# A change to a kernel

A Trainium2 kernel in raw Bass. Each change is traced through the code before it is run; then its result is given, and at the end why.

## The kernel

This version passes the check below. Parts that the changes do not touch are left out, as marked.

~~~python
import math
from contextlib import ExitStack
import concourse.bass as bass
from concourse import mybir
P = 128
ALU = mybir.AluOpType
ACT = mybir.ActivationFunctionType
F32 = mybir.dt.float32
F32R = mybir.dt.float32r
I32 = mybir.dt.int32
AX_X = mybir.AxisListType.X
HEAD_DIM = 32
HEADS_PER_GROUP = P // HEAD_DIM
TOK = 512
SUB = TOK // P
EPS = 1e-5
MASK_BIAS = -10000.0
class Memory:
    def __init__(self, nc, stack, phase):
        self.nc, self.stack, self.phase, self.sems = nc, stack, phase, []
# ... lines 21 to 24 left out
    def sbuf(self, name, shape, dtype=F32):
        return self.stack.enter_context(self.nc.sbuf_tensor(f"{self.phase}_{name}", shape, dtype))
    def psum(self, name, shape):
        return self.stack.enter_context(self.nc.psum_tensor(f"{self.phase}_{name}", shape, F32))
    def sem(self, name):
        self.sems.append(self.nc.alloc_semaphore(f"{self.phase}_{name}"))
        return self.sems[-1]
def wait_alone(eng, sem, value, passed):
    eng.wait_ge(sem, value)
    eng.sem_inc(passed, 1)
# ... lines 35 to 39 left out
def make_identity(nc, pool, identity, ident_done):
    nc.gpsimd.memset(identity[:], 0.0).then_inc(ident_done, 1)
    pool.wait_ge(ident_done, 1)
    nc.gpsimd.affine_select(out=identity[:], in_=identity[:], compare_op=ALU.not_equal, fill=1.0, base=0,
                            pattern=[[-1, P]], channel_multiplier=1).then_inc(ident_done, 1)
# ... lines 45 to 66 left out
        identity = m.sbuf("identity", [P, P])
# ... lines 68 to 90 left out
        turned = m.psum("turned", [P, n_turned, TOK])
# ... lines 92 to 96 left out
        ident_done = m.sem("ident_done")
        waits_passed = m.sem("waits_passed")
# ... lines 99 to 435 left out
    second = first = 0
# ... lines 437 to 440 left out
    sum_ready = {}
# ... lines 442 to 463 left out
        start, _, what = min(ready, key=lambda choice: choice[1]) if ready else min(choices)
# ... lines 465 to 489 left out
def attention_phase(nc, name, q_t, k_t, v, out, keys, tiles_per_stage, mask_rows=None):
    tokens = q_t.shape[2]
    batches = k_t.shape[2] // keys
    features = q_t.shape[1]
    groups_per_batch = features // P
    r_tiles = tiles_per_stage
    span = r_tiles * TOK
    stages_per_group = tokens // batches // span
    groups = batches * groups_per_batch
    stages = groups * stages_per_group
    heads = HEADS_PER_GROUP
    scale = 1.0 / math.sqrt(HEAD_DIM)
    masked = mask_rows is not None
    base = 3 * HEAD_DIM
    score_rows = base + (2 if masked else 0)
    exp_rows = score_rows + 2
    long = keys >= TOK
    n_k = -(-keys // P)
# ... lines 508 to 514 left out
        items = [(a, s, k0) for a in range(heads) for s in range(r_tiles * SUB) for k0 in range(0, keys, TOK)]
    else:
        items = [(a, s, 0) for a in range(heads) for s in range(0, r_tiles * SUB, 2)]
    parts = 1 if long else 2
    ring = 3 if long else 2
    n_items = len(items)
    per_head = n_items // heads
    n_reads = n_items + 1
    n_max = heads * r_tiles * SUB
    n_turned = n_max if n_max <= 32 else P
    p_slots = 8 if long else 4
# ... lines 526 to 530 left out
    n_sums = len(sum_ends)
    pool_ops = []
    for n, (a, b) in enumerate(sum_ends):
        pool_ops += [("pair", p) for p in range(a, b + 1)] + [("sum", n)] * (b > a)
    pair_slots = 4
# ... lines 536 to 546 left out
        at = 2 * sum_ends[p][1] + sum_lag
# ... lines 548 to 556 left out
    at = schedule.index(("first", n_parts - 1, 1))
    for _ in range(2):
# ... lines 559 to 564 left out
        at, (what, n, of) = schedule.index(after), job
# ... lines 566 to 573 left out
        last_sum = [job for job in schedule if job[0] == "add_up" and job[1] == (r + 1) * sums_per_tile - 1][0]
        of = last_sum[2]
# ... lines 576 to 583 left out
    tail += [(what, r, 0) for r in range(r_tiles) for what in ("take_weighted", "take_total", "divide")
             if (what, r, -1) in schedule]
# ... lines 586 to 589 left out
        what, number, of = job
# ... lines 591 to 600 left out
            if what == "second" and number == heads * (steps - n_k + tiles[-1]) + heads - 1:
                traffic.append((n, "k", j, of))
            if what == "weigh" and number == steps - n_k + tiles[-1]:
# ... lines 604 to 606 left out
    with ExitStack() as stack:
        m = Memory(nc, stack, name)
        k_move = m.sbuf("k_move", [P, heads, keys], F32R)
        k_hold = m.sbuf("k_hold", [P, heads, keys], F32R)
        q_hold = m.sbuf("q_hold", [P, heads, span], F32R)
        q_move = m.sbuf("q_move", [P, 2, heads, span], F32R)
        v_sb = m.sbuf("v_sb", [P, n_k, P])
        expo = m.sbuf("expo", [P, p_slots, heads, TOK])
        pair_sum = m.sbuf("pair_sum", [P, pair_slots, heads, TOK])
        ones = m.sbuf("ones", [P, HEAD_DIM])
        identity = m.sbuf("identity", [P, P])
        part_max = m.sbuf("part_max", [P, n_max, keys // TOK]) if long else None
        row_max = m.sbuf("row_max", [P, n_turned])
        max_high = m.sbuf("max_high", [n_max, P], F32R)
        max_low = m.sbuf("max_low", [n_max, P], F32R)
        sums = m.sbuf("sums", [P, TOK])
        inverse = m.sbuf("inverse", [P, TOK])
        unscaled = m.sbuf("unscaled", [P, TOK])
        mean = m.sbuf("mean", [P, 2, TOK])
        first = m.psum("first", [P, ring, TOK])
        second = m.psum("second", [P, ring, TOK])
        weighted = m.psum("weighted", [P, n_acc, TOK])
        total = m.psum("total", [P, n_acc, TOK])
        ident_done = m.sem("ident_done")
        first_constants = m.sem("first_constants")
        second_constants = m.sem("second_constants")
        k_move_loaded = [m.sem(f"k_move_loaded{h}") for h in range(len(head_sets))]
        k_hold_loaded = [m.sem(f"k_hold_loaded{j}") for j in range(len(sets))]
        v_loaded = [m.sem(f"v_loaded{j}") for j in range(len(sets))]
        q_hold_loaded = [m.sem(f"q_hold_loaded{h}") for h in range(len(head_sets))]
        q_move_loaded = m.sem("q_move_loaded")
        max_loaded = m.sem("max_loaded")
        first_done = m.sem("first_done")
        first_read = m.sem("first_read")
        row_max_done = m.sem("row_max_done")
        turned = m.sem("turned")
        max_high_done = m.sem("max_high_done")
        second_done = m.sem("second_done")
        exp_done = m.sem("exp_done")
        pool_done = m.sem("pool_done")
        weighted_done = m.sem("weighted_done")
        total_done = m.sem("total_done")
        sums_read = m.sem("sums_read")
        weighted_read = m.sem("weighted_read")
        inverse_done = m.sem("inverse_done")
        mean_done = m.sem("mean_done")
        out_stored = [m.sem(f"out_stored{u}") for u in range(2)]
        waits_passed = m.sem("waits_passed")
        def ge(eng, sem, value, alone=False):
            if isinstance(value, int) and value <= 0:
                return
            if alone and not isinstance(value, int):
                wait_alone(eng, sem, value, waits_passed)
            else:
                eng.wait_ge(sem, value)
        k_count = 16 * (3 + masked)
        n_constants = 2 + masked
        with nc.Block() as block:
            @block.sync
            def _(sp):
                def stacked(dst, src, parts, rows, cols, sem):
                    for j, part in enumerate(parts):
                        sp.dma_start(dst[j * HEAD_DIM:(j + 1) * HEAD_DIM].bitcast(F32),
                                     src[part, rows, cols].rearrange("(a d) t -> d a t", d=HEAD_DIM)).then_inc(sem, 16)
                def group_of(g):
                    return g // groups_per_batch, g % groups_per_batch
                def mask_of(b, n_heads, k0, n):
                    return mask_rows[b, :, k0:k0 + n].unsqueeze(1).to_broadcast([2, n_heads, n])
                def load_k_move(g, h):
                    b, group = group_of(g)
                    a, n = head_sets[h][0], len(head_sets[h])
                    stacked(k_move[:, a:a + n], k_t, (0, 0, 1), bass.ds(group * P + a * HEAD_DIM, n * HEAD_DIM),
                            bass.ds(b * keys, keys), k_move_loaded[h])
                    if masked:
                        sp.dma_start(k_move[base:base + 2, a:a + n].bitcast(F32), mask_of(b, n, 0, keys)).then_inc(
                            k_move_loaded[h], 16)
                def load_k_hold(g, j):
                    b, group = group_of(g)
                    k0, n = sets[j][0] * width, len(sets[j]) * width
                    stacked(k_hold[:, :, k0:k0 + n], k_t, (0, 0, 1), bass.ds(group * P, P),
                            bass.ds(b * keys + k0, n), k_hold_loaded[j])
                    if masked:
                        sp.dma_start(k_hold[base:base + 2, :, k0:k0 + n].bitcast(F32), mask_of(b, heads, k0, n)).then_inc(
                            k_hold_loaded[j], 16)
                def load_v(g, j):
                    b, group = group_of(g)
                    k0, n = sets[j][0], len(sets[j])
                    sp.dma_start(v_sb[0:width, k0:k0 + n],
                                 v[bass.ds(b * keys + k0 * width, n * width), bass.ds(group * P, P)]
                                 .rearrange("(k p) d -> p k d", p=width)).then_inc(v_loaded[j], 16)
                def query_slice(i, r=0, n=span):
                    b, group = group_of(i // stages_per_group)
                    return group, bass.ds(b * (tokens // batches) + (i % stages_per_group) * span + r * TOK, n)
                def load_q_hold(i, h):
                    group, cols = query_slice(i)
                    a, n = head_sets[h][0], len(head_sets[h])
                    stacked(q_hold[:, a:a + n], q_t, (0, 1, 0), bass.ds(group * P + a * HEAD_DIM, n * HEAD_DIM), cols,
                            q_hold_loaded[h])
                def load_q_move(i):
                    group, cols = query_slice(i)
                    stacked(q_move[:, i % 2], q_t, (0, 1, 0), bass.ds(group * P, P), cols, q_move_loaded)
                def load_max(i):
                    ge(sp, first_read, n_reads * (i + 1), alone=True)
                    for row, src in ((score_rows, max_high), (score_rows + 1, max_low)):
                        sp.dma_start(q_move[row:row + 1, i % 2].rearrange("o a (s t) -> o (a s) t", t=P).bitcast(F32),
                                     src[:].bitcast(F32)).then_inc(max_loaded, 16)
                def store_out(i, r):
                    n = i * r_tiles + r
                    ge(sp, mean_done, n + 1, alone=True)
                    group, cols = query_slice(i, r, TOK)
                    sp.dma_start(out[bass.ds(group * P, P), cols], mean[:, r % n_acc]).then_inc(out_stored[r % n_acc], 16)
                def stage(i, g, qt):
# ... lines 719 to 723 left out
                    after = (i + 2) // stages_per_group if isinstance(i, int) or stages_per_group == 1 else g + 1
# ... lines 725 to 778 left out
            def _(pool):
# ... lines 780 to 786 left out
                def add_pairs(i):
# ... lines 788 to 805 left out
            def _(pe):
                def first_pass(i, part):
                    n, half = part // parts, part % parts
                    a, s, k0 = items[n]
# ... lines 810 to 815 left out
                    if long:
                        mm = nc.tensor.matmul(first[:, n % ring],
# ... lines 818 to 820 left out
                    else:
                        mm = nc.tensor.matmul(first[:, n % ring, half * keys:(half + 1) * keys],
# ... lines 823 to 826 left out
                def turn_max(i):
                    ge(pe, row_max_done, i + 1)
                    nc.tensor.transpose(first[0:n_turned, 0, 0:P], row_max[:], identity[:]).then_inc(turned, 1)
                def second_pass(i, n):
# ... lines 831 to 839 left out
                    held = n - ring if n >= ring else (heads * steps - 1 - n) // ring * ring + n - heads * steps
# ... lines 841 to 844 left out
                def weigh(i, t):
# ... lines 846 to 853 left out
                    for a in range(heads):
                        cols = slice(a * HEAD_DIM, (a + 1) * HEAD_DIM)
                        mm = nc.tensor.matmul(weighted[cols, r % n_acc], v_sb[0:width, k, cols],
                                              expo[0:width, t % p_slots, a], start=k == 0, stop=k == n_k - 1)
                    mm.then_inc(weighted_done, 1)
                def add_up(i, p):
                    r, k = p // sums_per_tile, p % sums_per_tile
                    a, b = sum_ends[p]
                    op = pool_ops.index(("sum", p) if b > a else ("pair", a))
                    slot = a % pair_slots
                    if k == 0:
                        ge(pe, sums_read, i * r_tiles + r - n_acc + 1)
                    ge(pe, pool_done, len(pool_ops) * i + op + 1)
                    for a in range(heads):
                        cols = slice(a * HEAD_DIM, (a + 1) * HEAD_DIM)
                        mm = nc.tensor.matmul(total[cols, r % n_acc], ones[0:width], pair_sum[0:width, slot, a],
                                              start=k == 0, stop=k == sums_per_tile - 1)
                    mm.then_inc(total_done, 1)
# ... lines 872 to 901 left out
            def _(act):
                def exponential(i, n):
                    t, a = n // heads, n % heads
                    if a == 0:
                        ge(act, weighted_done, steps * i + t - p_slots + 1)
                        if t % 2 == 0:
                            last = (t - p_slots) // 2 % (r_tiles * pairs)
                            ge(act, pool_done,
                               len(pool_ops) * (i - (t < p_slots)) + pool_ops.index(("pair", last)) + 1)
                    ge(act, second_done, heads * steps * i + n + 1)
                    nc.scalar.activation(expo[0:width, t % p_slots, a], second[0:width, n % ring], ACT.Exp,
                                         scale=scale).then_inc(exp_done, 1)
                def take_weighted(i, r):
                    n = i * r_tiles + r
                    ge(act, weighted_done, steps * i + n_k * (r + 1))
                    ge(act, mean_done, n)
                    nc.scalar.activation(unscaled[:], weighted[:, r % n_acc], ACT.Copy).then_inc(weighted_read, 1)
# ... lines 919 to 938 left out
            def _(dve):
                if masked:
                    nc.vector.memset(q_hold[base:base + 2].bitcast(F32), 1.0).then_inc(first_constants, 1)
                nc.vector.memset(row_max[:], 0.0).then_inc(first_constants, 1)
                nc.vector.memset(ones[:], 1.0).then_inc(first_constants, 1)
                dve.wait_ge(first_constants, n_constants)
                def maxima(i, n):
                    a, s, k0 = items[n]
                    ge(dve, first_done, n_items * i + n + 1)
                    if long:
# ... lines 949 to 951 left out
                        nc.vector.tensor_reduce(part_max[:, a * r_tiles * SUB + s, k:k + 1], first[:, n % ring],
                                                AX_X, ALU.max).then_inc(first_read, 1)
                    else:
                        if n == 0:
                            ge(dve, turned, i)
                        at = a * r_tiles * SUB + s
                        nc.vector.tensor_reduce(
                            row_max[:, at:at + 2], first[:, n % ring, 0:2 * keys].rearrange("p (s k) -> p s k", k=keys),
                            AX_X, ALU.max).then_inc(first_read if n < n_items - 1 else row_max_done, 1)
                def split_max(i):
                    if long:
                        ge(dve, first_read, n_reads * i + n_items)
                        ge(dve, turned, i)
                        nc.vector.tensor_reduce(row_max[:, 0:n_max], part_max[:], AX_X, ALU.max).then_inc(row_max_done, 1)
                    ge(dve, max_loaded, 32 * i)
                    ge(dve, turned, i + 1)
                    nc.vector.tensor_copy(max_high[:], first[0:n_max, 0, 0:P]).then_inc(max_high_done, 1)
                    ge(dve, max_high_done, i + 1)
                    nc.vector.tensor_tensor(max_low[:], first[0:n_max, 0, 0:P], max_high[:].bitcast(F32),
                                            ALU.subtract).then_inc(first_read, 1 if long else 2)
                def divide(i, r, part):
                    n = i * r_tiles + r
                    if part < 2:
                        ge(dve, sums_read, n + 1)
                        ge(dve, mean_done, n)
                        cols = slice(part * (TOK // 2), (part + 1) * (TOK // 2))
                        nc.vector.reciprocal(inverse[:, cols], sums[:, cols]).then_inc(inverse_done, 1)
                    else:
                        u = r % n_acc
                        ge(dve, inverse_done, 2 * (n + 1))
                        ge(dve, weighted_read, n + 1)
                        ge(dve, out_stored[u], 16 * (i * (r_tiles // n_acc) + r // n_acc))
                        nc.vector.tensor_tensor(mean[:, u], unscaled[:], inverse[:], ALU.mult).then_inc(mean_done, 1)
                def stage(i, with_last, with_next):
                    pending = []
                    for what, n, of in schedule:
                        if of == -1 and not with_last or of == 1 and not with_next:
                            continue
                        if what == "first" and n % parts == parts - 1:
                            maxima(i + 1, n // parts)
                        elif what == "turn":
                            split_max(i + 1)
                        elif what == "divide":
                            pending += [(i + of, n, part) for part in range(3)]
                        if pending and (what == "second" and n % 2 == 1 or not with_next):
                            divide(*pending.pop(0))
                    for job in pending:
                        divide(*job)
                for n in range(n_items):
                    maxima(0, n)
                split_max(0)
                stage(0, False, True)
                with dve.Fori(1, stages - 1) as i:
                    stage(i, True, True)
                stage(stages - 1, True, False)
                for what, n, _ in tail:
# ... lines 1008 to 1013 stand in the diff
    chunks = dim // P
    pieces = next(n for n in range(-(-keys // P), keys) if keys % n == 0)
    piece = keys // pieces
    assert keys <= TOK
    with ExitStack() as stack:
        m = Memory(nc, stack, "context")
        raw = m.sbuf("raw", [P, 2, chunks, dim])
        w_high = m.sbuf("w_high", [P, 2, chunks, dim], F32R)
        w_low = m.sbuf("w_low", [P, 2, chunks, dim], F32R)
        c_raw = m.sbuf("c_raw", [P, chunks, keys])
        c_high = m.sbuf("c_high", [P, chunks, keys], F32R)
        c_low = m.sbuf("c_low", [P, chunks, keys], F32R)
        k_high = m.sbuf("k_high", [P, chunks, keys], F32R)
        k_low = m.sbuf("k_low", [P, chunks, keys], F32R)
        v_sb = m.sbuf("v_sb", [P, pieces, dim])
        mask_raw = m.sbuf("mask_raw", [batches, batch_keys], I32)
        bias = m.sbuf("bias", [batches, batch_keys])
        bias_high = m.sbuf("bias_high", [batches, batch_keys], F32R)
        bias_low = m.sbuf("bias_low", [batches, batch_keys], F32R)
        result = m.psum("result", [P, 4 + pieces, TOK])
# ... lines 1034 to 1043 left out
        with nc.Block() as block:
            @block.sync
            def _(sp):
# ... lines 1047 to 1051 left out
                for part, src in ((0, bias_high), (1, bias_low)):
                    sp.dma_start(mask_rows[:, part], src[:].bitcast(F32)).then_inc(stored, 16)
                for g in range(chunks):
                    sp.wait_ge(result_ready, g + 1)
                    for part, src in ((0, k_high), (1, k_low)):
                        sp.dma_start(k_t[part, g * P:(g + 1) * P, :], src[:, g].bitcast(F32)).then_inc(stored, 16)
                for n in range(pieces):
                    sp.wait_ge(result_ready, chunks + n + 1)
                    sp.dma_start(v[n * piece:(n + 1) * piece, :], v_sb[0:piece, n]).then_inc(stored, 16)
                sp.wait_ge(stored, 16 * (2 + 2 * chunks + pieces))
            @block.scalar
            def _(act):
                act.wait_ge(c_loaded, 16)
                nc.scalar.activation(c_high[:], c_raw[:], ACT.Copy).then_inc(high_done, 1)
                for k in range(2):
                    act.wait_ge(w_loaded[k], 16)
                    nc.scalar.activation(w_high[:, k], raw[:, k], ACT.Copy).then_inc(high_done, 1)
                for g in range(chunks):
                    act.wait_ge(product_done, g + 1)
                    nc.scalar.activation(k_high[:, g], result[:, g, 0:keys], ACT.Copy).then_inc(k_high_done, 1)
            @block.vector
            def _(dve):
                dve.wait_ge(high_done, 1)
                nc.vector.tensor_tensor(c_low[:], c_raw[:], c_high[:].bitcast(F32), ALU.subtract).then_inc(split_done, 1)
                for k in range(2):
                    dve.wait_ge(high_done, k + 2)
                    nc.vector.tensor_tensor(w_low[:, k], raw[:, k], w_high[:, k].bitcast(F32),
                                            ALU.subtract).then_inc(split_done, 1)
# ... lines 1080 to 1096 left out
            def _(pe):
                pe.wait_ge(split_done, 2)
                for g in range(chunks):
                    for c in range(chunks):
                        cols = slice(g * P, (g + 1) * P)
                        mm = product(nc, result[:, g, 0:keys], (w_high[:, 0, c, cols], w_low[:, 0, c, cols]),
# ... lines 1103 to 1105 left out
                for n in range(pieces):
                    for c in range(chunks):
                        cols = slice(n * piece, (n + 1) * piece)
                        mm = product(nc, result[0:piece, chunks + n], (c_high[:, c, cols], c_low[:, c, cols]),
                                     (w_high[:, 1, c], w_low[:, 1, c]), c == 0, c == chunks - 1)
                    mm.then_inc(product_done, 1)
def mlp_phase(nc, x_in, xn, w1, b1, w2, b2, out):
# ... lines 1113 to 1119 left out
    ring = 4
    slots = 2
    with ExitStack() as stack:
# ... lines 1123 to 1152 left out
        waits_passed = m.sem("waits_passed")
# ... lines 1154 to 1164 left out
        with nc.Block() as block:
            @block.sync
            def _(sp):
# ... lines 1168 to 1175 left out
                def load_set(k):
# ... lines 1177 to 1179 left out
                    if k % 2 == 0:
                        src = w1.rearrange("(c p) n -> p c n", p=P)[:, :, j * per_set * P:(j + 1) * per_set * P]
                    else:
                        src = w2.rearrange("(k p) n -> p k n", p=P)[:, j * per_set:(j + 1) * per_set]
# ... lines 1184 to 1206 left out
            def _(pe):
                def first_product(t, u, j):
# ... lines 1209 to 1214 left out
                    cols = slice(j % per_set * P, (j % per_set + 1) * P)
                    for c in range(chunks):
                        mm = product(nc, hidden_sum[:, j % ring],
# ... lines 1218 to 1220 left out
                def second_product(t, j):
# ... lines 1222 to 1224 left out
                    for s in range(SUB):
                        if j == 0 and not (isinstance(t, int) and t == 0):
                            pe.wait_ge(out_done, SUB * (t - 1) + s + 1)
                        cols = slice(s * P, (s + 1) * P)
                        mm = product(nc, out_sum[:, s], (h_high[:, j % slots, cols], h_low[:, j % slots, cols]),
# ... lines 1230 to 1243 left out
            def _(act):
# ... lines 1245 to 1250 left out
                def split_high(k):
                    act.wait_ge(w_loaded[k % 2], 16 * (k // 2 + 1))
                    to = w1_high if k % 2 == 0 else w2_high
                    nc.scalar.activation(to[:, k // 2], raw[:, k % 2], ACT.Copy).then_inc(w_high_done, 1)
# ... lines 1255 to 1264 left out
            def _(dve):
                def split_h(t, j):
# ... lines 1267 to 1271 left out
                    nc.vector.tensor_tensor(h_low[:, j % slots], h[:, j % 2], h_high[:, j % slots].bitcast(F32),
                                            ALU.subtract).then_inc(h_ready, 1)
                def add_bias(t, u):
                    dve.wait_ge(x_loaded[u], 16 * (t // 2 + 1))
                    for s in range(SUB):
                        nc.vector.tensor_tensor(x[:, u, s], x[:, u, s], b2_row[:], ALU.add).then_inc(bias_added, 1)
                def finish(t, u):
                    dve.wait_ge(h_used, steps * (t + 1))
                    dve.wait_ge(bias_added, SUB * (t + 1))
                    for s in range(SUB):
                        nc.vector.tensor_tensor(x[:, u, s], out_sum[:, s], x[:, u, s], ALU.add).then_inc(out_done, 1)
# ... lines 1283 to 1291 left out
                def split_low(k):
                    dve.wait_ge(w_high_done, k + 1)
                    high, low = (w1_high, w1_low) if k % 2 == 0 else (w2_high, w2_low)
                    nc.vector.tensor_tensor(low[:, k // 2], raw[:, k % 2], high[:, k // 2].bitcast(F32),
                                            ALU.subtract).then_inc(w_ready, 1)
                split_low(0)
                split_low(1)
                dve.wait_ge(bias_loaded, 32)
                in_pairs(dve, tile)
                finish(tiles - 1, 1)
def transformer_block(nc, x, ctx_t, mask, ln0_w, ln0_b, wq, wk, wv, sa_w, ln1_w, ln1_b, cq_w, ck_w, cv_w, ca_w,
                      ln2_w, ln2_b, fc1_w, fc1_b, fc2_w, fc2_b, out):
    tokens, dim = x.shape
    batches, batch_keys = mask.shape
    def scratch(name, shape):
        return nc.dram_tensor(name, shape, F32, kind="Internal").ap()
    q_t = scratch("q_t", [2, dim, tokens])
    k_t = scratch("k_t", [2, dim, tokens])
    v = scratch("v", [tokens, dim])
    self_t = scratch("self_t", [dim, tokens])
    x1 = scratch("x1", [tokens, dim])
    cq_t = scratch("cq_t", [2, dim, tokens])
    ck_t = scratch("ck_t", [2, dim, batches * batch_keys])
    cv = scratch("cv", [batches * batch_keys, dim])
    mask_rows = scratch("mask_rows", [batches, 2, batch_keys])
    cross_t = scratch("cross_t", [dim, tokens])
# ... lines 1318 to 1324 stand in the diff
    token_phase(nc, "late", x1, ln2_w, ln2_b, attn=cross_t, proj_w=ca_w, x_out=x2, xn_out=xn_t)
    mlp_phase(nc, x2, xn_t, fc1_w, fc1_b, fc2_w, fc2_b, out)
def kernel(**inputs):
    import numpy as np
    import concourse.bacc as bacc
    from concourse.bass_utils import run_bass_kernel_spmd
    def arr(name):
        return np.asarray(inputs[name])
    def turned(a):
        return np.ascontiguousarray(a.T)
    def columns(a):
        return np.ascontiguousarray(a.reshape(-1, P).T)
    x = arr("x")
    batches, length, dim = x.shape
    w = {k: arr(f"L0_xattn_{k}") for k in ("ln0_w", "ln0_b", "qkv_w", "sa_proj_w", "ln1_w", "ln1_b", "q_w", "k_w", "v_w",
                                           "ca_proj_w", "ln2_w", "ln2_b", "fc1_w", "fc1_b", "fc2_w", "fc2_b")}
    arrays = {
        "x": np.ascontiguousarray(x.reshape(batches * length, dim)),
        "ctx_t": turned(arr("ctx_1024").reshape(-1, dim)),
        "mask": np.ascontiguousarray(arr("mask_BxS2_ik0")),
# ... lines 1345 to 1360 left out
~~~

## The check

Each version is built for the chip and then run in the instruction-level simulator with its race detector on. The run must end, and the outputs must be finite and agree with the reference within bounds. A version can fail by a data race, a semaphore race, a deadlock, NaN or inf, wrong values, a read of memory that it has not written, or a refusal by the build. The simulator fills memory that was never written with NaN and refuses most reads of bytes that still belong to an earlier tile. The race detector takes semaphore waits and drains, with what follows from them, as order. Queue order serves between TensorE's matmuls and transposes, except in the row-tile case below; on another engine it does not order a compute instruction's write after an earlier compute instruction's read, whatever the distance. It also counts as data races, when nothing orders them, two engines on one PSUM bank and 32-partition quadrant, reads included; two matmuls from different row tiles of one tiling mode into one bank and quadrant; and two Pool instructions in which different Q7 cores both read or both write the same 16 partitions, the cores being counted from each operand's start partition. A wait on an engine's compute instruction covers its earlier compute instructions. Most reads of SBUF or PSUM bytes last written under another tensor's name are refused, padding included.

## Change 1, to the kernel above

~~~diff
--- before.py
+++ after.py
@@ -1008,6 +1008,418 @@
                     if what == "divide":
                         for part in range(3):
                             divide(stages - 1, n, part)
+def self_phase(nc, name, q_t, k_t, v, out, batches):
+    tokens, features = q_t.shape[2], q_t.shape[1]
+    keys = tokens // batches
+    heads = HEADS_PER_GROUP
+    groups_per_batch = features // P
+    stages_per_group = keys // TOK
+    groups = batches * groups_per_batch
+    stages = groups * stages_per_group
+    scale = 1.0 / math.sqrt(HEAD_DIM)
+    base = 3 * HEAD_DIM
+    exp_rows = base + 2
+    n_k = keys // P
+    n_items = heads * SUB * (keys // TOK)
+    per_head = n_items // heads
+    n_max = heads * SUB
+    n_reads = n_items + 1
+    n_seconds = heads * n_k
+    blocks = n_k // 2
+    per_block = 2 * heads
+    firsts_per_block = n_items // blocks
+    ahead = per_head
+    turn_after = 2
+    ring = 3
+    p_slots = 8
+    pair_slots = 4
+    pieces = 4
+    k_set = n_k // 4
+    pool_ops = [("pair", 0), ("pair", 1), ("pair", 2), ("merge", 1), ("pair", 3), ("pair", 4), ("pair", 5), ("merge", 4),
+                ("pair", 6), ("pair", 7)]
+    summed = [0, 1, 3, 4, 6, 7]
+    sum_ready = [pool_ops.index(("merge", p) if ("merge", p) in pool_ops else ("pair", p)) + 1 for p in summed]
+    n_sums = len(summed)
+    sums_after = {0: [(-1, 4)], 1: [(-1, 5)], 4: [(0, 0), (0, 1)], 5: [(0, 2)], 7: [(0, 3)]}
+    slot_sum = {0: [0, 3], 1: [1], 2: [1, 4], 3: [2, 5]}
+    items = [(a, s, k0) for a in range(heads) for s in range(SUB) for k0 in range(0, keys, TOK)]
+    in_ring = [0, 1] + [(n + turn_after) % ring for n in range(turn_after, n_items)]
+    turn_slot = turn_after % ring
+    def reads_until(i, n):
+        if n < turn_after:
+            return n_reads * i + n + (1 if isinstance(i, int) and i == 0 else 0)
+        return n_reads * i + n + 1
+    def reads_until_turned(i):
+        if isinstance(i, int) and i == stages - 1:
+            return n_reads * (i + 1)
+        return n_reads * (i + 1) + turn_after
+    def slot_free(i, slot, before):
+        earlier = [n for n in range(before) if in_ring[n] == slot]
+        turn = slot == turn_slot and before > turn_after
+        if not earlier or (turn and earlier[-1] < turn_after):
+            if turn:
+                return reads_until_turned(i - 1) if not (isinstance(i, int) and i == 0) else 0
+            if isinstance(i, int) and i == 0:
+                return 0
+            return reads_until(i - 1, [n for n in range(n_items) if in_ring[n] == slot][-1])
+        return reads_until(i, earlier[-1])
+    first_of = [[] for _ in range(blocks)]
+    for n in range(n_items):
+        at = n + ahead
+        first_of[n // firsts_per_block].append((1, at) if at < n_items else (2, at - n_items))
+    with ExitStack() as stack:
+        m = Memory(nc, stack, name)
+        k_move = m.sbuf("k_move", [P, heads, keys], F32R)
+        k_hold = m.sbuf("k_hold", [P, heads, keys], F32R)
+        q_hold = m.sbuf("q_hold", [P, heads, TOK], F32R)
+        q_move = m.sbuf("q_move", [P, 2, heads, TOK], F32R)
+        v_sb = m.sbuf("v_sb", [P, n_k, P])
+        expo = m.sbuf("expo", [P, p_slots, heads, TOK])
+        pair_sum = m.sbuf("pair_sum", [P, pair_slots, heads, TOK])
+        ones = m.sbuf("ones", [P, HEAD_DIM])
+        identity = m.sbuf("identity", [P, P])
+        part_max = m.sbuf("part_max", [P, n_max, keys // TOK])
+        row_max = m.sbuf("row_max", [P, n_max])
+        max_high = m.sbuf("max_high", [n_max, P], F32R)
+        max_low = m.sbuf("max_low", [n_max, P], F32R)
+        unscaled = m.sbuf("unscaled", [P, TOK])
+        mean = m.sbuf("mean", [P, TOK])
+        first = m.psum("first", [P, ring, TOK])
+        second = m.psum("second", [P, ring, TOK])
+        weighted = m.psum("weighted", [P, TOK])
+        total = m.psum("total", [P, TOK])
+        ident_done = m.sem("ident_done")
+        ones_done = m.sem("ones_done")
+        rows_set = m.sem("rows_set")
+        k_move_loaded = [m.sem(f"k_move_loaded{a}") for a in range(heads)]
+        k_hold_loaded = [m.sem(f"k_hold_loaded{j}") for j in range(4)]
+        v_loaded = [m.sem(f"v_loaded{j}") for j in range(4)]
+        q_hold_loaded = [m.sem(f"q_hold_loaded{a}") for a in range(heads)]
+        q_move_loaded = m.sem("q_move_loaded")
+        max_loaded = m.sem("max_loaded")
+        first_done = m.sem("first_done")
+        first_read = m.sem("first_read")
+        row_max_done = m.sem("row_max_done")
+        turned = m.sem("turned")
+        max_high_done = m.sem("max_high_done")
+        second_done = m.sem("second_done")
+        exp_done = m.sem("exp_done")
+        pool_done = m.sem("pool_done")
+        weighted_done = m.sem("weighted_done")
+        total_done = m.sem("total_done")
+        weighted_read = m.sem("weighted_read")
+        inverse_done = m.sem("inverse_done")
+        mean_done = m.sem("mean_done")
+        out_stored = m.sem("out_stored")
+        waits_passed = m.sem("waits_passed")
+        def ge(eng, sem, value, alone=False):
+            if isinstance(value, int) and value <= 0:
+                return
+            if alone and not isinstance(value, int):
+                wait_alone(eng, sem, value, waits_passed)
+            else:
+                eng.wait_ge(sem, value)
+        with nc.Block() as block:
+            @block.sync
+            def _(sp):
+                def stacked(dst, src, parts, rows, cols, sem):
+                    for j, part in enumerate(parts):
+                        sp.dma_start(dst[j * HEAD_DIM:(j + 1) * HEAD_DIM].bitcast(F32),
+                                     src[part, rows, cols].rearrange("(a d) t -> d a t", d=HEAD_DIM)).then_inc(sem, 16)
+                def group_of(g):
+                    return g // groups_per_batch, g % groups_per_batch
+                def load_k_move(g, a):
+                    b, group = group_of(g)
+                    stacked(k_move[:, a:a + 1], k_t, (0, 0, 1), bass.ds(group * P + a * HEAD_DIM, HEAD_DIM),
+                            bass.ds(b * keys, keys), k_move_loaded[a])
+                def load_k_hold(g, j):
+                    b, group = group_of(g)
+                    k0, n = j * k_set * P, k_set * P
+                    stacked(k_hold[:, :, k0:k0 + n], k_t, (0, 0, 1), bass.ds(group * P, P), bass.ds(b * keys + k0, n),
+                            k_hold_loaded[j])
+                def load_v(g, j):
+                    b, group = group_of(g)
+                    k0 = j * k_set
+                    sp.dma_start(v_sb[:, k0:k0 + k_set],
+                                 v[bass.ds(b * keys + k0 * P, k_set * P), bass.ds(group * P, P)]
+                                 .rearrange("(k p) d -> p k d", p=P)).then_inc(v_loaded[j], 16)
+                def query_slice(i):
+                    b, group = group_of(i // stages_per_group)
+                    return group, bass.ds(b * keys + (i % stages_per_group) * TOK, TOK)
+                def load_q_hold(i, a):
+                    group, cols = query_slice(i)
+                    stacked(q_hold[:, a:a + 1], q_t, (0, 1, 0), bass.ds(group * P + a * HEAD_DIM, HEAD_DIM), cols,
+                            q_hold_loaded[a])
+                def load_q_move(i):
+                    group, cols = query_slice(i)
+                    stacked(q_move[:, i % 2], q_t, (0, 1, 0), bass.ds(group * P, P), cols, q_move_loaded)
+                def load_max(i):
+                    ge(sp, first_read, reads_until_turned(i), alone=True)
+                    for row, src in ((base, max_high), (base + 1, max_low)):
+                        sp.dma_start(q_move[row:row + 1, i % 2].rearrange("o a (s t) -> o (a s) t", t=P).bitcast(F32),
+                                     src[:].bitcast(F32)).then_inc(max_loaded, 16)
+                def store_out(i):
+                    ge(sp, mean_done, i + 1, alone=True)
+                    group, cols = query_slice(i)
+                    sp.dma_start(out[bass.ds(group * P, P), cols], mean[:]).then_inc(out_stored, 16)
+                def period(i, g, qt):
+                    number = i if isinstance(i, int) else None
+                    has_next = number is None or number < stages - 1
+                    has_after = number is None or number < stages - 2
+                    new_next = (qt + 1) % stages_per_group == 0 and has_next
+                    new_after = (qt + 2) % stages_per_group == 0 and has_after
+                    after = (i + 2) // stages_per_group if number is not None else g + 1
+                    def heads_free(a):
+                        if has_after:
+                            ge(sp, first_done, n_items * (i + 1) + per_head * (a + 1), alone=True)
+                            load_q_hold(i + 2, a)
+                            if new_after:
+                                load_k_move(after, a)
+                    def k_free(j):
+                        if new_next:
+                            ge(sp, second_done, n_seconds * i + heads * k_set * (j + 1), alone=True)
+                            load_k_hold(g + 1, j)
+                    def v_free(j):
+                        if new_next:
+                            ge(sp, weighted_done, n_k * i + k_set * (j + 1), alone=True)
+                            load_v(g + 1, j)
+                    if has_next:
+                        ge(sp, second_done, n_seconds * i, alone=True)
+                        ge(sp, q_move_loaded, 48 * (i + 1), alone=True)
+                        load_q_move(i + 1)
+                    heads_free(0)
+                    if qt == 0 and number != 0:
+                        ge(sp, weighted_done, n_k * i, alone=True)
+                        load_v(g, 3)
+                    k_free(0)
+                    heads_free(1)
+                    v_free(0)
+                    if number != 0:
+                        store_out(i - 1)
+                    k_free(1)
+                    heads_free(2)
+                    v_free(1)
+                    k_free(2)
+                    heads_free(3)
+                    if has_next:
+                        load_max(i + 1)
+                    v_free(2)
+                    k_free(3)
+                for a in range(heads):
+                    load_q_hold(0, a)
+                    load_k_move(0, a)
+                load_q_move(0)
+                sp.wait_ge(rows_set, 1)
+                for j in range(4):
+                    load_k_hold(0, j)
+                    load_v(0, j)
+                for a in range(heads):
+                    sp.wait_ge(first_done, per_head * (a + 1))
+                    load_q_hold(1, a)
+                sp.wait_ge(rows_set, 3)
+                load_max(0)
+                for qt in range(stages_per_group):
+                    period(qt, 0, qt)
+                with sp.Fori(1, groups - 1) as g:
+                    for qt in range(stages_per_group):
+                        period(g * stages_per_group + qt, g, qt)
+                for qt in range(stages_per_group):
+                    period((groups - 1) * stages_per_group + qt, groups - 1, qt)
+                store_out(stages - 1)
+                sp.wait_ge(out_stored, 16 * stages)
+            @block.gpsimd
+            def _(pool):
+                make_identity(nc, pool, identity, ident_done)
+                pool.wait_ge(ident_done, 2)
+                nc.gpsimd.memset(k_hold[base:base + 2].bitcast(F32), -1.0).then_inc(rows_set, 1)
+                for u in range(2):
+                    pool.wait_ge(rows_set, u + 1)
+                    nc.gpsimd.memset(q_move[base:base + 2, u].bitcast(F32), 0.0).then_inc(rows_set, 1)
+                pool.wait_ge(rows_set, 3)
+                def add_pairs(i):
+                    for at, (what, p) in enumerate(pool_ops):
+                        if what == "pair":
+                            t = 2 * p
+                            ge(pool, exp_done, n_seconds * i + heads * (t + 2))
+                            before = [n for n in slot_sum[p % pair_slots] if summed[n] < p]
+                            if before:
+                                ge(pool, total_done, n_sums * i + before[-1] + 1)
+                            else:
+                                ge(pool, total_done, n_sums * (i - 1) + slot_sum[p % pair_slots][-1] + 1)
+                            nc.gpsimd.tensor_tensor(pair_sum[:, p % pair_slots], expo[:, t % p_slots],
+                                                    expo[:, (t + 1) % p_slots], ALU.add).then_inc(pool_done, 1)
+                        else:
+                            ge(pool, pool_done, len(pool_ops) * i + at)
+                            nc.gpsimd.tensor_tensor(pair_sum[:, p % pair_slots], pair_sum[:, p % pair_slots],
+                                                    pair_sum[:, (p + 1) % pair_slots], ALU.add).then_inc(pool_done, 1)
+                add_pairs(0)
+                with pool.Fori(1, stages) as i:
+                    add_pairs(i)
+            @block.tensor
+            def _(pe):
+                def first_pass(i, n):
+                    a, s, k0 = items[n]
+                    if n % per_head == 0:
+                        ge(pe, q_hold_loaded[a], 48 * (i + 1))
+                        ge(pe, k_move_loaded[a], 48 * (i // stages_per_group + 1))
+                    ge(pe, first_read, slot_free(i, in_ring[n], n))
+                    nc.tensor.matmul(first[:, in_ring[n]], q_hold[0:base, a, s * P:(s + 1) * P],
+                                     k_move[0:base, a, k0:k0 + TOK], start=True, stop=True).then_inc(first_done, 1)
+                def turn_max(i):
+                    ge(pe, first_read, slot_free(i + 1, turn_slot, turn_after))
+                    ge(pe, row_max_done, i + 1)
+                    nc.tensor.transpose(first[0:n_max, turn_slot, 0:P], row_max[:], identity[:]).then_inc(turned, 1)
+                def second_pass(i, n):
+                    t, a = n // heads, n % heads
+                    if a == 0 and t % k_set == 0:
+                        ge(pe, k_hold_loaded[t // k_set], 48 * (i // stages_per_group + 1))
+                    if n == 0:
+                        ge(pe, q_move_loaded, 48 * (i + 1))
+                        ge(pe, max_loaded, 32 * (i + 1))
+                    held = n - ring if n >= ring else (n_seconds - 1 - n) // ring * ring + n - n_seconds
+                    ge(pe, exp_done, n_seconds * i + held + 1)
+                    nc.tensor.matmul(second[:, n % ring], k_hold[0:exp_rows, a, t * P:(t + 1) * P],
+                                     q_move[0:exp_rows, i % 2, a], start=True, stop=True).then_inc(second_done, 1)
+                def weigh(i, t):
+                    if t % k_set == 0:
+                        ge(pe, v_loaded[t // k_set], 16 * (i // stages_per_group + 1))
+                    if t == 0:
+                        ge(pe, weighted_read, i)
+                    ge(pe, exp_done, n_seconds * i + heads * (t + 1))
+                    for a in range(heads):
+                        cols = slice(a * HEAD_DIM, (a + 1) * HEAD_DIM)
+                        mm = nc.tensor.matmul(weighted[cols], v_sb[:, t, cols], expo[:, t % p_slots, a],
+                                              start=t == 0, stop=t == n_k - 1)
+                    mm.then_inc(weighted_done, 1)
+                def add_up(i, n):
+                    if n == 0:
+                        ge(pe, mean_done, i)
+                    ge(pe, pool_done, len(pool_ops) * i + sum_ready[n])
+                    for a in range(heads):
+                        cols = slice(a * HEAD_DIM, (a + 1) * HEAD_DIM)
+                        mm = nc.tensor.matmul(total[cols], ones[:], pair_sum[:, summed[n] % pair_slots, a],
+                                              start=n == 0, stop=n == n_sums - 1)
+                    mm.then_inc(total_done, 1)
+                def batch(i, j, with_last, with_this):
+                    for t in (2 * j - 2, 2 * j - 1):
+                        if t >= 0 and with_this:
+                            weigh(i, t)
+                        if t < 0 and with_last:
+                            weigh(i - 1, t + n_k)
+                    for of, n in sums_after.get(j, ()):
+                        if with_this if of == 0 else with_last:
+                            add_up(i + of, n)
+                def period(i, with_last, with_next, with_after):
+                    for j in range(blocks):
+                        for at in range(per_block):
+                            of, n = first_of[j][at]
+                            if with_next if of == 1 else with_after:
+                                first_pass(i + of, n)
+                            if of == 2 and n == turn_after - 1 and with_next:
+                                turn_max(i + 1)
+                            second_pass(i, j * per_block + at)
+                        batch(i, j, with_last, True)
+                pe.wait_ge(ident_done, 2)
+                pe.wait_ge(ones_done, 1)
+                for n in range(n_items):
+                    first_pass(0, n)
+                for n in range(turn_after):
+                    first_pass(1, n)
+                turn_max(0)
+                for n in range(turn_after, ahead):
+                    first_pass(1, n)
+                pe.wait_ge(rows_set, 3)
+                period(0, False, True, True)
+                with pe.Fori(1, stages - 2) as i:
+                    period(i, True, True, True)
+                period(stages - 2, True, True, False)
+                period(stages - 1, True, False, False)
+                batch(stages, 0, True, False)
+                batch(stages, 1, True, False)
+            @block.scalar
+            def _(act):
+                def exponential(i, n):
+                    t, a = n // heads, n % heads
+                    if a == 0:
+                        ge(act, weighted_done, n_k * i + t - p_slots + 1)
+                        if t % 2 == 0:
+                            p = (t - p_slots) // 2 % blocks
+                            ge(act, pool_done, len(pool_ops) * (i - (t < p_slots)) + pool_ops.index(("pair", p)) + 1)
+                    ge(act, second_done, n_seconds * i + n + 1)
+                    nc.scalar.activation(expo[:, t % p_slots, a], second[:, n % ring], ACT.Exp, scale=scale).then_inc(
+                        exp_done, 1)
+                def take_weighted(i):
+                    ge(act, weighted_done, n_k * (i + 1))
+                    ge(act, mean_done, i)
+                    nc.scalar.activation(unscaled[:], weighted[:], ACT.Copy).then_inc(weighted_read, 1)
+                def period(i, with_last):
+                    for n in range(n_seconds):
+                        exponential(i, n)
+                        if n == per_block + 1 and with_last:
+                            take_weighted(i - 1)
+                period(0, False)
+                with act.Fori(1, stages) as i:
+                    period(i, True)
+                take_weighted(stages - 1)
+            @block.vector
+            def _(dve):
+                nc.vector.memset(ones[:], 1.0).then_inc(ones_done, 1)
+                def maxima(i, n):
+                    a, s, k0 = items[n]
+                    ge(dve, first_done, n_items * i + n + 1)
+                    if n == 0:
+                        ge(dve, row_max_done, i)
+                    k = k0 // TOK
+                    nc.vector.tensor_reduce(part_max[:, a * SUB + s, k:k + 1], first[:, in_ring[n]], AX_X,
+                                            ALU.max).then_inc(first_read, 1)
+                    if n == n_items - 1:
+                        ge(dve, first_read, reads_until(i, n))
+                        ge(dve, turned, i)
+                        nc.vector.tensor_reduce(row_max[:], part_max[:], AX_X, ALU.max).then_inc(row_max_done, 1)
+                def split_max(i):
+                    ge(dve, max_loaded, 32 * i)
+                    ge(dve, turned, i + 1)
+                    nc.vector.tensor_copy(max_high[:], first[0:n_max, turn_slot, 0:P]).then_inc(max_high_done, 1)
+                    ge(dve, max_high_done, i + 1)
+                    nc.vector.tensor_tensor(max_low[:], first[0:n_max, turn_slot, 0:P], max_high[:].bitcast(F32),
+                                            ALU.subtract).then_inc(first_read, 1)
+                def invert(i, part):
+                    if part == 0:
+                        ge(dve, total_done, n_sums * (i + 1))
+                    cols = slice(part * (TOK // pieces), (part + 1) * (TOK // pieces))
+                    nc.vector.reciprocal(total[:, cols], total[:, cols]).then_inc(inverse_done, 1)
+                def divide(i):
+                    ge(dve, inverse_done, pieces * (i + 1))
+                    ge(dve, weighted_read, i + 1)
+                    ge(dve, out_stored, 16 * i)
+                    nc.vector.tensor_tensor(mean[:], total[:], unscaled[:], ALU.mult).then_inc(mean_done, 1)
+                def period(i, with_last, with_next, with_after):
+                    for j in range(blocks):
+                        for at in range(per_block):
+                            of, n = first_of[j][at]
+                            if with_next if of == 1 else with_after:
+                                maxima(i + of, n)
+                            if of == 2 and n == turn_after - 1 and with_next:
+                                split_max(i + 1)
+                            if with_last and j == 2 and at % 2 == 1:
+                                invert(i - 1, at // 2)
+                            if with_last and j == 3 and at == 1:
+                                divide(i - 1)
+                for n in range(n_items):
+                    maxima(0, n)
+                for n in range(turn_after):
+                    maxima(1, n)
+                split_max(0)
+                for n in range(turn_after, ahead):
+                    maxima(1, n)
+                period(0, False, True, True)
+                with dve.Fori(1, stages - 2) as i:
+                    period(i, True, True, True)
+                period(stages - 2, True, True, False)
+                period(stages - 1, True, False, False)
+                for part in range(pieces):
+                    invert(stages - 1, part)
+                divide(stages - 1)
 def context_phase(nc, ctx_t, mask, k_w, v_w, k_t, v, mask_rows):
     dim, keys = ctx_t.shape
     batches, batch_keys = mask.shape
@@ -1318,7 +1730,7 @@
     x2 = scratch("x2", [tokens, dim])
     xn_t = scratch("xn_t", [2, dim, tokens])
     token_phase(nc, "qkv", x, ln0_w, ln0_b, v_w=wv, v_out=v, qk=[(wq, q_t), (wk, k_t)])
-    attention_phase(nc, "self", q_t, k_t, v, self_t, tokens // batches, 1)
+    self_phase(nc, "self", q_t, k_t, v, self_t, batches)
     context_phase(nc, ctx_t, mask, ck_w, cv_w, ck_t, cv, mask_rows)
     token_phase(nc, "mid", x, ln1_w, ln1_b, attn=self_t, proj_w=sa_w, x_out=x1, qk=[(cq_w, cq_t)])
     attention_phase(nc, "cross", cq_t, ck_t, cv, cross_t, batch_keys, 4, mask_rows)
~~~

### Trace

1. The diff, in order.
 - Hunk 1 adds `self_phase`: its own tables (`pool_ops`, `summed`, `slot_sum`, `sums_after`, `in_ring`), SBUF and PSUM tensors, about thirty semaphores and five engine programs.
 - Hunk 2 replaces the self call of `attention_phase` with `self_phase(nc, "self", q_t, k_t, v, self_t, batches)`. The cross call stays.

2. Sizes. `pool_ops` names pairs 0 to 7 and `sums_after` reaches block 7, so the tables fit `blocks` = 8, `n_k` = 16, `keys` = 2048. Then `n_items` = 64, `per_head` = 16, `n_seconds` = 64, `per_block` = 8, `n_reads` = 65 and `n_sums` = 6.

3. Space. In bytes per partition:
 - `k_move`, `k_hold` and `pair_sum` take 32768 each.
 - `expo` takes 65536, `q_move` 16384, `q_hold` and `v_sb` 8192 each.
 - The small tensors take 6080.
 The total is 202688, against roughly 212992 usable by the Trainium skill's SBUF page. PSUM is 3 + 3 + 1 + 1 = 8 banks, which is all of them. Both fit.

4. The ring of `first`. `in_ring` gives n=0 slot 0, n=1 slot 1, n=2 slot 1, n=3 slot 2, n=4 slot 0, and n=61, 62, 63 slots 0, 1, 2; the turn uses slot 2. Does n=3 overwrite the turned maxima? `slot_free(1, 2, 3)` has no earlier item and `turn` is true, so it waits for `reads_until_turned(0)` = 67. DVE increments `first_read` to 64 over stage 0, to 66 with items 0 and 1 of stage 1, and to 67 with `split_max(0)`. The numbers agree. For a middle stage, (2,0) makes 130, (2,1) makes 131 and `split_max(1)` 132, and the function gives 65*2+2 = 132. For the last stage no later items come first, so 65*stages is right. The turn itself waits for `reads_until(i, 63)`, 64 at stage 0. This ring closes.

5. Constants. `ones` is written by DVE and PE waits on `ones_done`. Rows 96 and 97 of `k_hold` and `q_move` are set by Pool, `rows_set` reaches 3, and both PE and `load_max(0)` wait for it. The first products read only rows 0:96, which come from three DMAs and a count of 48. Start partition 96 is a quadrant start. `identity` is waited for with `ident_done` 2.

6. Pool pair sums, opening with the table:
 `pool_ops` = pair 0, pair 1, pair 2, merge 1, pair 3, pair 4, pair 5, merge 4, pair 6, pair 7.
 `summed = [0, 1, 3, 4, 6, 7]`, and `sum_ready` = 1, 4, 5, 8, 9, 10.
 Each pair waits by `before = [n for n in slot_sum[p % pair_slots] if summed[n] < p]`. If this is non-empty it waits for `total_done` of `n_sums * i + before[-1] + 1`.
 Question: does each pair wait only for a sum whose inputs come earlier in Pool's program?

7. By hand at i = 0:
 - Pair 0: slot 0, entries [0, 3], `summed` 0 and 4, none below 0. The other branch gives 6*(-1)+3+1 = -2, which `ge` skips. `pool_done` becomes 1.
 - Pair 1: slot 1, entries [1], `summed[1]` = 1, not below 1. The value is -4, skipped. `pool_done` becomes 2.
 - Pair 2: slot 2, entries [1, 4], `summed` 1 and 6. Since 1 < 2, `before` = [1]. The wait is `total_done` >= 0 + 1 + 1 = 2.

8. Who raises `total_done` to 2? Only `mm.then_inc(total_done, 1)` in `add_up`. The second increment comes from `add_up(0, 1)`, issued in `batch(0, 4, ...)`. It first executes `ge(pe, pool_done, len(pool_ops) * i + sum_ready[n])`, that is 4. `pool_done` reaches 4 only with merge 1, two instructions behind pair 2 on Pool. Pool stands at 2. So pair 2 waits for sum 1, sum 1 waits for merge 1, and merge 1 sits behind pair 2. The Trainium skill's page on hangs lists an unsatisfiable set of dependencies or semaphore waits among the usual causes of a kernel hang.

9. Can anything else release it? `add_up(0, 0)` gives 1 only. Sum 2 and later follow on PE behind sum 1. No other line increments `total_done` or `pool_done`. The cycle is also independent of timing. It spreads too: `exponential(0, 48)` at t = 12 waits for pair 2, `pool_done` >= 3, so ACT stops as well.

10. The other pairs: pair 3 in slot 3 has [2, 5] with `summed` 3 and 7, none below 3, so it does not wait on itself. Pair 4 has [0], pair 5 has [1], pair 6 has [1] and pair 7 has [2], all sums completed earlier. Slot 1 at the next stage: merge 4 read it, and pair 0's wait on sum 3 of the previous stage covers merge 4. Only pair 2 is wrong, because its slot's entry 1 is the sum that it itself feeds.

11. Races before the hang. `maxima(1, 0)` waits for `row_max_done` 1 before overwriting `part_max`. `load_q_hold(1, a)` waits for `first_done` of its head. `load_max(0)` waits for `first_read` 67. The first eight `expo` slots are fresh, and `second` reuse waits on `exp_done`. The in-place reciprocal of `total` and its division come only at stage 1, after PE's sums, and are never reached. No disorder appears in the prefix.

12. Weighing. The cycle at pair 2 of stage 0 is certain on every schedule and stops the first stage of the self attention. Nothing found precedes it. The forecast is a deadlock on Pool's wait for `total_done` >= 2, with PE waiting for `pool_done` >= 4.

Verdict before the run: it deadlocks (chance of passing: 2 in 100).

### Result

The version deadlocked.

~~~text
DeadlockException: Deadlock detected!
simulate(): machine quiescent with 55 timeline(s) still parked — deadlock:
  core 0 I-2601: parked on SemWait { wait: SyncWait { sync_type: semaphore, id: 121, ant_name: Some("self_first_done"), wait_mode: sem_ge_imm, wait_value: Some(128), wait_reg: None }, receive_overhead_ns: 0 }
  core 0 I-3491: parked on SemWait { wait: SyncWait { sync_type: semaphore, id: 130, ant_name: Some("self_total_done"), wait_mode: sem_ge_imm, wait_value: Some(2), wait_reg: None }, receive_overhead_ns: 35 }
  core 0 I-3978: parked on SemWait { wait: SyncWait { sync_type: semaphore, id: 128, ant_name: Some("self_pool_done"), wait_mode: sem_ge_imm, wait_value: Some(4), wait_reg: None }, receive_overhead_ns: 29 }
[cut]
~~~

## Trying a fix

Steps 6 to 8 found this cycle. In the message, `self_total_done` 2 is Pool's wait at pair 2 and `self_pool_done` 4 is PE's in `add_up(0, 1)`. `self_first_done` 128 is SP's `heads_free(3)`, since PE stops at 120. The list is cut.

~~~diff
--- before.py
+++ after.py
@@ -1242,5 +1242,5 @@
                             t = 2 * p
                             ge(pool, exp_done, n_seconds * i + heads * (t + 2))
-                            before = [n for n in slot_sum[p % pair_slots] if summed[n] < p]
+                            before = [n for n in slot_sum[p % pair_slots] if sum_ready[n] <= at]
                             if before:
                                 ge(pool, total_done, n_sums * i + before[-1] + 1)
~~~

Only sums whose last Pool operation precedes the pair now count as earlier. Pair 2, `at` 2 against `sum_ready[1]` = 4, waits for sum 4 of the previous stage; pairs 4 to 7 keep sums 0, 1, 1, 2. Pair 6 still follows merge 1's read of slot 2, and pair 1 follows merge 4 through pair 0's wait. Space is unchanged. The remaining risk is a fault in later stages that the hang hid; the counts recounted there close. Chance of passing: 88 in 100.

The patched version passed the check.

The pass confirms that the deadlock is gone and that no hidden fault shows in the check; the patched version was not run on a chip. The patch cures the fault: pair 2's impossible wait goes, and the waits of the other pairs stay the same. It gives up no overlap and no part of the change. Comparing `summed[n] < p - 1` would by the code select the same sums, untested.

## Why change 1 failed

A semaphore wait cannot pass if the increment that it needs lies behind it, on its own queue or through another engine. The rule comes from the code. Before the change, the self attention called `attention_phase`, whose printed lines hold neither `slot_sum` nor a `"merge"` operation; the body of its `add_pairs` is left out. A chip would hang too; the Trainium skill's page on hangs lists unsatisfiable waits as a cause (not run).

The trace in hindsight. The forecast of a deadlock was right, and steps 7 and 8 decided it.

Step 8 is false in "two instructions behind pair 2": in `pool_ops` merge 1 is the very next operation.

Step 9 is false in "`exponential(0, 48)` at t = 12 waits for pair 2" as what stops ACT. PE issued blocks 0 to 4 only, 40 second passes, so ACT stops earlier, at n = 40, waiting for `second_done` >= 41.

Step 1's "about thirty semaphores" is loose: the code of `self_phase` allocates 36.

Step 2 inferred `keys` = 2048 from the tables, since the shapes are not printed. The parked `first_done` 128 = 64 + 16*4 agrees with it. The version was built and reached the simulator, so step 3's finding that it fits holds. The failing run tests step 11 only up to the hang, but the patched version differs in one line, the condition that builds `before`, and passed the race detector, which agrees with step 11.

To carry over. Where a table decides which consumer a slot's producer waits for, run each producer at the first stage and at a later one and check that the awaited count does not need that producer's own output or a later instruction on its queue, above all where a merge folds two slots into one sum.
